# A change to a kernel

A Trainium2 kernel in raw Bass. Each change is traced through the code before it is run; then its result is given, and at the end why.

## The inputs

The reference program's inputs, by name, type and shape:

~~~text
dense_ctx: float32 [512, 16]
ids: int32 [512, 27]
tbl_0: float32 [1250, 128]
tbl_1: float32 [1000, 128]
tbl_2: float32 [12500, 128]
tbl_3: float32 [1250, 128]
tbl_4: float32 [125000, 128]
tbl_5: float32 [1000, 128]
tbl_6: float32 [12500, 128]
tbl_7: float32 [1000, 128]
tbl_8: float32 [1000, 128]
tbl_9: float32 [1250, 128]
tbl_10: float32 [1000, 128]
tbl_11: float32 [12500, 128]
tbl_12: float32 [12500, 128]
tbl_13: float32 [12500, 128]
tbl_14: float32 [12500, 128]
tbl_15: float32 [1250, 128]
tbl_16: float32 [1000, 128]
tbl_17: float32 [1000, 128]
tbl_18: float32 [1250, 128]
tbl_19: float32 [12500, 128]
tbl_20: float32 [12500, 128]
tbl_21: float32 [1250, 128]
tbl_22: float32 [1250, 128]
tbl_23: float32 [1250, 128]
tbl_24: float32 [1250, 128]
tbl_25: float32 [1000, 128]
tbl_26: float32 [1250, 128]
W_top1: float32 [367, 512]
b_top1: float32 [512]
W_top2: float32 [512, 256]
b_top2: float32 [256]
W_top3: float32 [256, 1]
~~~

## The kernel

This version passes the check below. Parts that the changes do not touch are left out, as marked.

~~~python
from contextlib import ExitStack
import concourse.bass as bass
import concourse.mybir as mybir
import numpy as np
FP32 = mybir.dt.float32
FP32R = mybir.dt.float32r
INT32 = mybir.dt.int32
INT16 = mybir.dt.int16
ALU = mybir.AluOpType
ACT = mybir.ActivationFunctionType
P = 128
BATCH = 512
DIM = 128
ROWS = [1250, 1000, 12500, 1250, 125000, 1000, 12500, 1000, 1000, 1250, 1000, 12500, 12500, 12500,
        12500, 1250, 1000, 1000, 1250, 12500, 12500, 1250, 1250, 1250, 1250, 1000, 1250]
NF = len(ROWS)
DENSE = 16
H1, H2 = 512, 256
TILES = BATCH // P
NS = 10
SMALLEST = sorted(range(NF), key=lambda f: (ROWS[f], f))[:NS]
FULL = 4
SELECTED = SMALLEST[:2] + SMALLEST[8:] + SMALLEST[2:8]
LOOKED_UP = [f for f in range(NF) if f not in SELECTED]
SLOTS = LOOKED_UP + SELECTED
NL = len(LOOKED_UP)
CHUNKS = [-(-ROWS[f] // P) for f in SELECTED]
MAX_CHUNKS = max(CHUNKS)
SIZES = sorted(set(CHUNKS))
TABLE_SLOTS = NS - FULL
SLOT_CHUNKS = [max(CHUNKS[r::TABLE_SLOTS]) for r in range(TABLE_SLOTS)]
SLOT_AT = [sum(SLOT_CHUNKS[:r]) * DIM for r in range(TABLE_SLOTS + 1)]
PART = BATCH // 2
UNITS = [((k,), 0, BATCH) for k in range(FULL)]
UNITS += [((k, k + 1), h * PART, PART) for h in range(2) for k in range(FULL, NS, 2)]
NU = len(UNITS)
EARLY_UNITS = FULL + (NS - FULL) // 2
UNIT_PIECES = [[(k, c) for k in tables for c in range(0, CHUNKS[k], BATCH // count)]
               for tables, _, count in UNITS]
FIRST_PIECE = [sum(map(len, UNIT_PIECES[:u])) for u in range(NU + 1)]
ACT_PIECES = 2
DVE_PIECES = [FIRST_PIECE[u] + p for u in range(NU) for p in range(len(UNIT_PIECES[u]) - ACT_PIECES)]
DISTANCES = [sum(ACT_PIECES * BATCH // count for *_, count in UNITS[:u]) for u in range(NU + 1)]
FIRST_DVE = [FIRST_PIECE[u] - ACT_PIECES * u for u in range(NU + 1)]
FIRST_UNIT = [min(u for u in range(NU) if k in UNITS[u][0]) for k in range(NS)]
STEPS = [2] + [1] * (NS - 1)
STEPS_BY = [sum(STEPS[:k]) for k in range(NS + 1)]
PER_BANK = 4
NG = -(-NL // PER_BANK)
LOOKUP_GROUPS = [list(range(g * NL // NG, (g + 1) * NL // NG)) for g in range(NG)]
QUAD = 32
SIDE = P // QUAD
GROUPS = P // SIDE
HALF = GROUPS // 2
PARTS = 4
RUN = QUAD // PARTS
LAST = TILES - 1
MIXED = NL // SIDE * SIDE
assert NL - MIXED <= PER_BANK and MIXED // SIDE == PER_BANK
FOURS = MIXED // SIDE
LAST_GROUPS = [(part, 0, FOURS) for part in range(PARTS - 1)] + [(PARTS - 1, 0, FOURS - 1), (PARTS - 1, FOURS - 1, FOURS)]
GROUPS_OF = [NG] * LAST + [1 + len(LAST_GROUPS)]
LOOKUPS_ALL = sum(GROUPS_OF)
PART_READ = [NG * LAST + 2 + max(n for n, group in enumerate(LAST_GROUPS) if group[0] == part) for part in range(PARTS)]
WIDTH = 4
def pack_plan():
    steps, pairs = [], []
    blocks = range(1, NF, WIDTH)
    for b0 in blocks:
        rows = min(WIDTH, NF - b0)
        steps.append(("rectangle", b0, rows, b0))
        pairs += [(a, b) for b in range(b0, b0 + rows) for a in range(b0)]
    for r in range(1, WIDTH):
        inner = [b0 for b0 in blocks if b0 + r < NF]
        steps.append(("triangles", r, len(inner), r))
        pairs += [(b0 + x, b0 + r) for b0 in inner for x in range(r)]
    return steps, pairs
def pair_view(square, kind, at, count, width):
    if kind == "rectangle":
        rows = square[:, at * QUAD:(at + count) * QUAD].rearrange("p (r x) -> p r x", x=QUAD)
        return rows[:, :, 0:width]
    diagonal = WIDTH * (QUAD + 1)
    first = (1 + at) * QUAD + 1
    rows = square[:, first:first + diagonal * count].rearrange("p (i y) -> p i y", y=diagonal)
    return rows[:, :, 0:width]
PACKING, PAIRS = pack_plan()
NPAIRS = NF * (NF - 1) // 2
FEATURES = NPAIRS + DENSE
K1 = -(-FEATURES // P)
K2, K3 = H1 // P, H2 // P
WRITTEN = [sum(count * width for *_, count, width in PACKING[:n]) for n in range(len(PACKING) + 1)]
PACKED_BY = [min(n for n, w in enumerate(WRITTEN) if w >= min((k + 1) * P, NPAIRS)) for k in range(K1)]
ROOM = WIDTH * (QUAD + 1) * -(-NF // WIDTH) + 2 * QUAD + 1
ONEHOT_RING = 8
ACT_RING = 2
RAW_RING = 4
ROWS_RING = 8
WARM_UP = 14
WARM_LAST = 6
IDS_PIECES = [(0, 1), (1, 2), (2, FULL), (FULL, NS)]
IDS_PIECE = [n for n, (a, b) in enumerate(IDS_PIECES) for _ in range(a, b)]
UNIT_LOOKUPS = [1, 0, 1, 1, 1, 1, 2]
def by_part(ids):
    return ids.reshape(TILES, SIDE, PARTS, RUN, -1).transpose(0, 2, 1, 3, 4).reshape(BATCH, -1)
def lookups_of(t, g):
    if t < LAST:
        return LOOKUP_GROUPS[g]
    if g == 0:
        return list(range(MIXED, NL))
    part, first, last = LAST_GROUPS[g - 1]
    return [(part, x) for x in range(first, last)]
def feature_rows():
    at = []
    for a, b in PAIRS:
        i, j = sorted((SLOTS[a], SLOTS[b]))
        at.append(j * (j - 1) // 2 + i)
    return at + list(range(NPAIRS, FEATURES))
def schedule():
    lookups = [(t, g) for t in range(TILES) for g in range(GROUPS_OF[t])]
    order = []
    def transpose(n=1):
        for _ in range(n):
            order.append(("transpose", *lookups.pop(0)))
    def select(u, first=0, last=None):
        order.append(("select", u, first, len(UNIT_PIECES[u]) if last is None else last))
    def steps(t, *names):
        for name, *which in names:
            order.append((name, t, *which))
    def gram(t, *parts):
        order.extend(("gram", t, part) for part in parts)
    def split_for(u):
        order.extend(("split", k) for k in range(NS) if FIRST_UNIT[k] == u)
    def make(u):
        order.append(("make", u))
        order.append(("ready", u))
# ... lines 136 to 163 left out
    steps(0, ("layer2", 0))
    gram(1, 1)
    steps(0, ("layer2", 1))
    transpose()
    gram(1, 2)
    steps(0, ("layer3",))
# ... lines 170 to 178 left out
    transpose()
    steps(1, ("layer1", 0))
    gram(2, 0)
    steps(1, ("layer1", 1))
    gram(2, 1)
    steps(1, ("layer2", 0))
    gram(2, 2)
    transpose()
    steps(1, ("layer2", 1))
    transpose()
    gram(2, 3)
    steps(2, ("pack",))
    steps(1, ("layer3",))
    transpose()
    gram(3, 0)
    gram(3, 1)
    steps(2, ("features",))
    transpose()
    steps(2, ("layer1", 0), ("layer1", 1))
    gram(3, 2)
    transpose()
    steps(2, ("layer2", 0), ("layer2", 1))
    transpose()
    gram(3, 3)
    steps(3, ("pack",))
    steps(2, ("layer3",))
    order.append(("last", LAST))
    assert not lookups
    return order
SCHEDULE = schedule()
def tower(nc, dense, ids, ids_rows, ids_mixed, first_rows, tables, mixed_tables, w1, b1, w2, b2, w3, out):
    with ExitStack() as ctx:
        def sb(name, shape, dt=FP32):
            return ctx.enter_context(nc.sbuf_tensor(name, shape, dt))
        def ps(name, shape):
            return ctx.enter_context(nc.psum_tensor(name, shape, FP32))
        def sem(name):
            return ctx.enter_context(nc.semaphore(name))
        ids_sb = sb("ids_sb", [P, TILES, NL], INT32)
        mixed_sb = sb("mixed_sb", [P, 3, PARTS * MIXED // SIDE], INT32)
        rows_sb = sb("rows_sb", [P, ROWS_RING, PER_BANK, DIM])
        embT = sb("embT", [P, TILES, PARTS, QUAD * NF + QUAD - NF])
        identity = sb("identity", [P, P])
        feats = sb("feats", [P, TILES, K1 * P])
# ... lines 223 to 236 left out
        sums = sb("sums", [P, NF, GROUPS])
        square = sb("square", [P, ROOM])
# ... lines 239 to 244 left out
        gram = ps("gram", [P, 2, BATCH])
# ... lines 246 to 268 left out
        transposed = sem("transposed")
        lookups_read = sem("lookups_read")
        selected_read = sem("selected_read")
        gram_full = sem("gram_full")
        sums_act = sem("sums_act")
        sums_dve = sem("sums_dve")
        square_done = sem("square_done")
        packed = sem("packed")
        featsT_full = sem("featsT_full")
        featsT_done = sem("featsT_done")
        l1_full = sem("l1_full")
        h1_done = sem("h1_done")
        l2_full = sem("l2_full")
        h2_done = sem("h2_done")
        l3_full = sem("l3_full")
        y_done = sem("y_done")
        third_full = sem("third_full")
        third_read = sem("third_read")
        last_feats_full = sem("last_feats_full")
        last_feats_done = sem("last_feats_done")
        last_l1_full = sem("last_l1_full")
        last_h1_act = sem("last_h1_act")
        last_h1_dve = sem("last_h1_dve")
        last_l2_full = sem("last_l2_full")
        last_h2_act = sem("last_h2_act")
        last_h2_dve = sem("last_h2_dve")
        def samples(t0, t1):
            return embT[:, t0:t1, :, 0:QUAD * NF].rearrange("p t i (s f) -> p (t i) s f", f=NF)
        def gram_entries(half):
            return gram[:, half, 0:NF * HALF].rearrange("p (j g) -> p j g", g=HALF)
        def features_bank(t):
            return picked[:, 0, 0:K1 * P] if t == LAST - 1 else mlp[:, 0, 0:K1 * P]
        last_feats = [rowsT[:, 0, 0:P], rowsT[:, 1, 0:P], picked[:, 0, 0:P]]
        last_l1 = [gram[:, 0, 0:P], mlp[:, 1, 0:P], gram[:, 1, 0:P], mlp[:, 0, 0:P]]
        last_l2 = [picked[:, 1, 0:P], rowsT[:, 0, 0:P]]
        last_l3 = rowsT[0:1, 1, 0:P]
        def number_ps(size):
            at = 2 * P + size * MAX_CHUNKS
            return mlp[:, 1, at:at + MAX_CHUNKS]
        SETUP = len(SIZES) + 2
        def step_chunks(k, step):
            n = CHUNKS[k]
            return step * n // STEPS[k], (step + 1) * n // STEPS[k]
        def table_columns(k, first, last):
            at = SLOT_AT[k % TABLE_SLOTS]
            return slice(at + first * DIM, at + last * DIM)
        block = ctx.enter_context(nc.Block())
        @block.sync
        def _(sp):
            def load_ids(n):
                first, last = IDS_PIECES[n]
                sp.dma_start(ids_all[:, first:last, :],
                             ids_rows[first:last, :].unsqueeze(0).broadcast_to([P, last - first, BATCH])
                             ).then_inc(ids_all_in[n], 16)
            def load_table(k):
                n = CHUNKS[k]
                if k >= 2:
                    sp.wait_ge(table_in[(k - 2) % RAW_RING], 16 * ((k - 2) // RAW_RING + 1))
                if k >= RAW_RING:
                    sp.wait_ge(lo_done, STEPS_BY[k - RAW_RING + 1])
                sp.dma_start(raw[:, k % RAW_RING, 0:n * DIM],
                             tables[SELECTED[k]].rearrange("(p c) d -> p (c d)", c=n)
                             ).then_inc(table_in[k % RAW_RING], 16)
            sp.dma_start(ids_sb[:, :, :], ids).then_inc(ids_in, 16)
            load_ids(0)
            sp.wait_ge(ids_in, 16)
# ... lines 335 to 347 left out
            for dst, src in ((w3_sb, w3), (b1_sb, b1), (b2_sb, b2)):
                sp.dma_start(dst[:, :], src).then_inc(small_in, 16)
            sp.dma_start(feats[:, :, NPAIRS:FEATURES], dense.rearrange("(t p) e -> p t e", p=P)).then_inc(dense_in, 16)
            sp.dma_start(w1_sb[:, :, :], w1.rearrange("(k p) n -> p k n", p=P)).then_inc(w1_in, 16)
            sp.dma_start(w2_sb[:, :, :], w2.rearrange("(k p) n -> p k n", p=P)).then_inc(w2_in, 16)
            sp.wait_ge(y_done, TILES)
            sp.dma_start(out.rearrange("n o -> o n"), y_sb[:, :]).then_inc(out_done, 16)
            sp.wait_ge(out_done, 16)
        @block.gpsimd
        def _(pool):
# ... lines 358 to 360 left out
            pool.memset(identity[:, :], 0.0).then_inc(setup, 1)
            pool.wait_ge(setup, len(SIZES) + 1)
            pool.affine_select(out=identity[:, :], in_=identity[:, :], compare_op=ALU.not_equal, fill=1.0,
                               base=0, pattern=[[-1, P]], channel_multiplier=1).then_inc(setup, 1)
# ... lines 365 to 385 left out
        def _(act):
            def split_hi(k):
                act.wait_ge(table_in[k % RAW_RING], 16 * (k // RAW_RING + 1))
                if k >= TABLE_SLOTS:
                    act.wait_ge(piece_used, FIRST_PIECE[FIRST_UNIT[k - TABLE_SLOTS] + 1])
                for step in range(STEPS[k]):
                    first, last = step_chunks(k, step)
                    act.activation(hi[:, table_columns(k, first, last)],
                                   raw[:, k % RAW_RING, first * DIM:last * DIM], ACT.Copy).then_inc(hi_done, 1)
            def read_selected(u):
                tables, first, count = UNITS[u]
                act.wait_ge(piece_used, FIRST_PIECE[u + 1])
                n = len(tables)
                slot = NL + tables[0]
                t0, t1 = first // P, (first + count) // P
                act.activation(samples(t0, t1)[:, :, :, slot:slot + n],
                               picked[:, u % 2, :].rearrange("p (k i s) -> p i s k", k=n, s=QUAD),
                               ACT.Copy).then_inc(selected_read, 1)
            def read_lookups(t, g):
                group = lookups_of(t, g)
                arrived = rowsT[:, (t * NG + g) % 2, 0:len(group) * P]
                act.wait_ge(transposed, t * NG + g + 1)
                if t == LAST and g:
                    part, first, last = LAST_GROUPS[g - 1]
                    act.activation(samples(t, t + 1)[:, part, :, first * SIDE:last * SIDE],
                                   arrived.rearrange("p (f s) -> p s f", s=QUAD),
                                   ACT.Copy).then_inc(lookups_read, 1)
                else:
                    act.activation(samples(t, t + 1)[:, :, :, group[0]:group[-1] + 1],
                                   arrived.rearrange("p (f i s) -> p i s f", i=PARTS, s=QUAD),
                                   ACT.Copy).then_inc(lookups_read, 1)
            def onehots_act(u):
                tables, first, count = UNITS[u]
                r = u % ACT_RING
                act.wait_ge(ids_all_in[IDS_PIECE[tables[-1]]], 16)
                if u >= ACT_RING:
                    act.wait_ge(piece_used, FIRST_PIECE[u - ACT_RING + 1])
                for p in range(ACT_PIECES):
                    k, c = UNIT_PIECES[u][p - ACT_PIECES]
                    size = SIZES.index(CHUNKS[k])
                    for x in range(BATCH // count):
                        column = p * BATCH + x * count
                        act.activation(onehot_act[:, r, column:column + count],
                                       ids_all[:, k, first:first + count], ACT.Abs,
                                       bias=minus[:, size, c + x:c + x + 1]).then_inc(distance_done, 1)
                act.wait_ge(distance_done, DISTANCES[u + 1])
                act.activation(onehot_act[:, r, :], onehot_act[:, r, :], ACT.Relu,
                               bias=1.0, scale=-1.0).then_inc(onehot_act_done, 1)
            act.wait_ge(number_done, len(SIZES))
            for n, chunks in enumerate(SIZES):
                act.activation(minus[:, n, 0:chunks], number[:, n, 0:chunks], ACT.Copy,
                               scale=-1.0).then_inc(negated, 1)
            act.wait_ge(negated, len(SIZES))
            for step in SCHEDULE:
                if step[0] == "split":
                    split_hi(step[1])
                elif step[0] == "make":
                    onehots_act(step[1])
                elif step[0] == "select":
                    _, u, first, last = step
                    if last == len(UNIT_PIECES[u]):
                        read_selected(u)
                elif step[0] == "transpose":
                    read_lookups(step[1], step[2])
                elif step[0] == "gram":
                    _, t, part = step
                    if part == 1:
                        act.wait_ge(gram_full, 2 * t + 1)
                        if t:
                            act.wait_ge(square_done, t)
                        act.activation(sums[:, :, 0:HALF], gram_entries(0), ACT.Copy).then_inc(sums_act, 1)
                elif step[0] == "layer3":
                    t = step[1]
                    act.wait_ge(l3_full, t + 1)
                    act.activation(y_sb[:, t * P:(t + 1) * P], mlp[0:1, 0, 0:P], ACT.Copy).then_inc(y_done, 1)
                elif step[0] == "last":
                    for k in range(K1):
                        act.wait_ge(last_feats_full, k + 1)
                        if k == 0:
                            act.wait_ge(l1_full, 2 * LAST)
                        act.activation(featsT[:, k * P:(k + 1) * P], last_feats[k], ACT.Copy).then_inc(last_feats_done, 1)
                    for m in range(0, K2, 2):
                        act.wait_ge(last_l1_full, m + 1)
                        if m == 0:
                            act.wait_ge(l2_full, K3 * LAST)
                        act.activation(h1T[:, m * P:(m + 1) * P], last_l1[m], ACT.Relu,
                                       bias=b1_sb[:, m:m + 1]).then_inc(last_h1_act, 1)
                    act.wait_ge(last_l2_full, 1)
                    act.activation(h2T[:, 0:P], last_l2[0], ACT.Relu, bias=b2_sb[:, 0:1]).then_inc(last_h2_act, 1)
                elif step[0] == "features":
                    t = step[1]
                    act.wait_ge(featsT_full, t + 1)
                    if t:
                        act.wait_ge(l1_full, 2 * t)
                    act.activation(featsT[:, :], features_bank(t), ACT.Copy).then_inc(featsT_done, 1)
                elif step[0] == "layer1":
                    _, t, half = step
                    if t == 0 and half == 0:
                        act.wait_ge(small_in, 16 * 3)
                    if t and half == 0:
                        act.wait_ge(l2_full, K3 * t)
                    act.wait_ge(l1_full, 2 * t + half + 1)
                    for m in range(2 * half, 2 * half + 2):
                        act.activation(h1T[:, m * P:(m + 1) * P], mlp[:, half, (m % 2) * P:(m % 2 + 1) * P],
                                       ACT.Relu, bias=b1_sb[:, m:m + 1]).then_inc(h1_done, 1)
                elif step[0] == "layer2":
                    _, t, m = step
# ... lines 493 to 498 left out
        def _(dve):
            def subtract(k, first, last):
                return dve.tensor_tensor(lo[:, table_columns(k, first, last)],
                                         raw[:, k % RAW_RING, first * DIM:last * DIM],
                                         hi[:, table_columns(k, first, last)], ALU.subtract)
            def split_lo(k, half):
                if STEPS[k] == 2:
                    dve.wait_ge(hi_done, STEPS_BY[k] + half + 1)
                    subtract(k, *step_chunks(k, half)).then_inc(lo_done, 1)
                elif half == 0:
                    dve.wait_ge(hi_done, STEPS_BY[k] + 1)
                    subtract(k, 0, CHUNKS[k] // 2)
                else:
                    subtract(k, CHUNKS[k] // 2, CHUNKS[k]).then_inc(lo_done, 1)
# ... lines 513 to 529 left out
            def get_ready(u):
                pairs = list(range(0, len(UNIT_PIECES[u]) - ACT_PIECES, 2))
                halves = [(k, half) for k in range(NS) if FIRST_UNIT[k] == u for half in range(2)]
                if u == 0:
                    for p in pairs:
                        onehots(u, p)
                    pairs = []
                while pairs or halves:
                    if halves:
                        split_lo(*halves.pop(0))
                    if pairs:
                        onehots(u, pairs.pop(0))
            dve.wait_ge(setup, len(SIZES))
            for n, chunks in enumerate(SIZES):
                dve.tensor_copy(number[:, n, 0:chunks], number_i[:, n, 0:chunks]).then_inc(number_done, 1)
            for n, chunks in enumerate(SIZES):
                dve.tensor_copy(number_ps(n)[:, 0:chunks], number_i[:, n, 0:chunks]).then_inc(number_ps_done, 1)
            dve.memset(embT[:, :, :, QUAD * NF:], 0.0).then_inc(pad_done, 1)
            dve.memset(feats[:, :, FEATURES:K1 * P], 0.0).then_inc(pad_done, 1)
            dve.wait_ge(number_ps_done, len(SIZES))
            for step in SCHEDULE:
                if step[0] == "ready":
                    get_ready(step[1])
                elif step[0] == "gram":
                    _, t, part = step
                    if t == LAST:
                        if part >= 2:
                            first = part % 2 * RUN
                            dve.wait_ge(third_full if part == 2 else gram_full, 1 if part == 2 else 2 * t + 2)
                            if part == 2:
                                dve.wait_ge(square_done, t)
                            dve.tensor_copy(sums[:, :, part * RUN:(part + 1) * RUN],
                                            gram_entries(1)[:, :, first:first + RUN]
                                            ).then_inc(third_read if part == 2 else sums_dve, 1)
                    elif part == PARTS - 1:
                        dve.wait_ge(gram_full, 2 * t + 2)
                        if t:
                            dve.wait_ge(square_done, t)
                        dve.tensor_copy(sums[:, :, HALF:GROUPS], gram_entries(1)).then_inc(sums_dve, 1)
                elif step[0] == "pack":
                    t = step[1]
                    if t == 0:
                        dve.wait_ge(mixed_in, 32)
                        dve.tensor_tensor(mixed_sb[:, 2, :], mixed_sb[:, 0, :], mixed_sb[:, 1, :], ALU.add
                                          ).then_inc(mixed_done, 1)
                    dve.wait_ge(sums_act, t + 1)
                    dve.wait_ge(sums_dve, t + 1)
                    if t:
                        dve.wait_ge(packed, len(PACKING) * t)
                    dve.transpose(square[:, 0:NF * QUAD], sums[:, :, :].rearrange("p j g -> p (j g)")
                                  ).then_inc(square_done, 1)
                    dve.wait_ge(square_done, t + 1)
                    for at, packing in zip(WRITTEN, PACKING):
                        count, width = packing[2:]
                        dst = feats[:, t, at:at + count * width].rearrange("p (r x) -> p r x", x=width)
                        dve.tensor_copy(dst, pair_view(square, *packing)).then_inc(packed, 1)
                elif step[0] == "last":
                    for m in range(1, K2, 2):
                        dve.wait_ge(last_l1_full, m + 1)
                        dve.tensor_scalar(h1T[:, m * P:(m + 1) * P], last_l1[m], b1_sb[:, m:m + 1], 0.0,
                                          ALU.add, ALU.max).then_inc(last_h1_dve, 1)
                    dve.wait_ge(last_l2_full, 2)
                    dve.tensor_scalar(h2T[:, P:2 * P], last_l2[1], b2_sb[:, 1:2], 0.0,
                                      ALU.add, ALU.max).then_inc(last_h2_dve, 1)
                    dve.wait_ge(l3_full, TILES)
                    dve.tensor_copy(y_sb[:, LAST * P:], last_l3).then_inc(y_done, 1)
        @block.tensor
        def _(pe):
            pe.wait_ge(setup, SETUP)
            for _ in range(WARM_UP):
                pe.matmul(rowsT[:, 1, 0:P], identity[:, :], identity[:, :], start=True, stop=True)
            for step in SCHEDULE:
                if step[0] == "select":
# ... lines 603 to 606 left out
                    for p in range(first, last):
# ... lines 608 to 618 left out
                        for x in range(BATCH // count):
# ... lines 620 to 626 left out
                            if new:
                                pe.wait_ge(lo_done, STEPS_BY[k] + step_of + 1)
                            final = pe.matmul(picked[:, u % 2, at:at + count], lo[:, table_columns(k, c, c + 1)],
                                              ones[:, x * count:(x + 1) * count],
                                              start=False, stop=(c == CHUNKS[k] - 1))
                        final.then_inc(piece_used, 1)
                elif step[0] == "transpose":
                    _, t, g = step
                    n = t * NG + g
                    pe.wait_ge(gathered[t][g], 16 * len(lookups_of(t, g)))
                    if n >= 2:
                        pe.wait_ge(lookups_read, n - 1)
                    for x in range(len(lookups_of(t, g))):
                        last = pe.transpose(rowsT[:, n % 2, x * P:(x + 1) * P],
                                            rows_sb[:, n % ROWS_RING, x, :], identity[:, :])
                    last.then_inc(transposed, 1)
                elif step[0] == "gram":
                    _, t, part = step
                    half, first = part // 2, part % 2 * HALF // 2
                    if part == 0:
                        if t == 0:
                            pe.wait_ge(pad_done, 2)
                        pe.wait_ge(selected_read, EARLY_UNITS if t < 2 else NU)
                        if t < LAST:
                            pe.wait_ge(lookups_read, NG * (t + 1))
                    if t == LAST:
                        pe.wait_ge(lookups_read, PART_READ[part])
                    if t and first == 0:
                        pe.wait_ge(sums_act if half == 0 else sums_dve, t)
                    if t == LAST and part == PARTS - 1:
                        pe.wait_ge(third_read, 1)
                    for g in range(first, first + HALF // 2):
                        for q in range(SIDE):
                            at = (q * RUN + g - first) * NF
                            last = pe.matmul(gram_entries(half)[q * QUAD:(q + 1) * QUAD, :, g],
                                             embT[:, t, part, at:at + QUAD], embT[:, t, part, at:at + NF],
                                             start=True, stop=True)
                    if first:
                        last.then_inc(gram_full, 1)
                    elif t == LAST and part == 2:
                        last.then_inc(third_full, 1)
                elif step[0] == "features":
                    t = step[1]
                    if t == 0:
                        pe.wait_ge(dense_in, 16)
                    if t == 1:
                        pe.wait_ge(y_done, t)
                    for k in range(K1):
                        pe.wait_ge(packed, len(PACKING) * t + PACKED_BY[k])
                        last = pe.transpose(features_bank(t)[:, k * P:(k + 1) * P],
                                            feats[:, t, k * P:(k + 1) * P], identity[:, :])
                    last.then_inc(featsT_full, 1)
                elif step[0] == "layer1":
                    _, t, half = step
                    if t == 0 and half == 0:
                        pe.wait_ge(w1_in, 16)
                    pe.wait_ge(featsT_done, t + 1)
                    if t == LAST - 1 and half == 0:
                        pe.wait_ge(y_done, t)
                    for m in range(2 * half, 2 * half + 2):
                        for k in range(K1):
# ... lines 688 to 690 left out
                elif step[0] == "layer2":
# ... lines 692 to 694 left out
                    for k in range(K2):
                        pe.wait_ge(h1_done, K2 * t + (K2 if m else max(k + 1, 2)))
                        last = pe.matmul(mlp[:, m, 0:P], w2_sb[:, k, m * P:(m + 1) * P],
                                         h1T[:, k * P:(k + 1) * P], start=(k == 0), stop=(k == K2 - 1))
# ... lines 699 to 708 left out
                elif step[0] == "last":
                    pe.wait_ge(lookups_read, LOOKUPS_ALL)
                    for _ in range(WARM_LAST):
                        pe.matmul(last_l3[0:1, :], identity[:, 0:1], identity[:, :], start=True, stop=True)
                    def last_features(k):
                        pe.wait_ge(packed, len(PACKING) * LAST + PACKED_BY[k])
                        pe.transpose(last_feats[k], feats[:, LAST, k * P:(k + 1) * P],
                                     identity[:, :]).then_inc(last_feats_full, 1)
                    last_features(0)
                    last_features(1)
                    for k in range(K1):
                        pe.wait_ge(last_feats_done, k + 1)
                        for m in range(K2):
                            if k == 0:
                                pe.wait_ge((sums_act, h1_done, sums_dve, y_done)[m], (TILES, K2 * LAST, TILES, LAST)[m])
                            done = pe.matmul(last_l1[m], w1_sb[:, k, m * P:(m + 1) * P], featsT[:, k * P:(k + 1) * P],
                                             start=(k == 0), stop=(k == K1 - 1))
                            if k == K1 - 1:
                                done.then_inc(last_l1_full, 1)
                        if k + 2 < K1:
                            last_features(k + 2)
                    for k in range(K2):
                        pe.wait_ge(last_h1_dve if k % 2 else last_h1_act, k // 2 + 1)
                        for m in range(K3):
                            done = pe.matmul(last_l2[m], w2_sb[:, k, m * P:(m + 1) * P], h1T[:, k * P:(k + 1) * P],
                                             start=(k == 0), stop=(k == K2 - 1))
                            if k == K2 - 1:
                                done.then_inc(last_l2_full, 1)
                    for k in range(K3):
                        pe.wait_ge(last_h2_dve if k else last_h2_act, 1)
                        done = pe.matmul(last_l3, w3_sb[:, k:k + 1], h2T[:, k * P:(k + 1) * P],
                                         start=(k == 0), stop=(k == K3 - 1))
                    done.then_inc(l3_full, 1)
def kernel(**inputs):
    import concourse.bacc as bacc
    from concourse.bass_utils import run_bass_kernel_spmd
    def columns(v):
        return np.ascontiguousarray(np.asarray(v).reshape(-1, P).T)
    def table(f):
        rows = np.asarray(inputs[f"tbl_{f}"])
        if f not in SELECTED:
            return np.ascontiguousarray(rows)
        padded = np.zeros((CHUNKS[SELECTED.index(f)] * P, DIM), rows.dtype)
        padded[:ROWS[f]] = rows
        return padded
    w1 = np.asarray(inputs["W_top1"])
    w1_rows = np.zeros((K1 * P, H1), w1.dtype)
    w1_rows[:FEATURES] = w1[feature_rows()]
    ids = np.ascontiguousarray(by_part(np.asarray(inputs["ids"])))
    arrays = {
        "in_dense": np.ascontiguousarray(inputs["dense_ctx"]),
        "in_ids": np.ascontiguousarray(ids[:, LOOKED_UP].reshape(TILES, P, NL).transpose(1, 0, 2)),
        "in_ids_rows": np.ascontiguousarray(ids.T[SELECTED]).view(np.int16).reshape(NS, BATCH, 2)[:, :, 0].copy(),
        **{f"in_tbl_{f}": table(f) for f in range(NF)},
        "in_w1": w1_rows,
        "in_b1": columns(inputs["b_top1"]),
        "in_w2": np.ascontiguousarray(inputs["W_top2"]),
        "in_b2": columns(inputs["b_top2"]),
        "in_w3": columns(inputs["W_top3"]),
    }
    last = ids[LAST * P:, LOOKED_UP[:MIXED]].reshape(PARTS, QUAD, MIXED // SIDE, SIDE)
    firsts = np.cumsum([0] + [ROWS[f] for f in LOOKED_UP[:MIXED - 1]]).reshape(MIXED // SIDE, SIDE).T
    arrays |= {
        "in_ids_mixed": np.ascontiguousarray(last.transpose(3, 1, 0, 2)).reshape(P, -1),
        "in_first_rows": np.ascontiguousarray(np.broadcast_to(
            firsts[:, None, None, :], (SIDE, QUAD, PARTS, MIXED // SIDE))).reshape(P, -1).astype(ids.dtype),
        "in_mixed_tables": np.concatenate([np.asarray(inputs[f"tbl_{f}"]) for f in LOOKED_UP[:MIXED]]),
    }
    nc = bacc.Bacc("TRN2", target_bir_lowering=False, num_devices=1)
    dram = {name: nc.dram_tensor(name, a.shape, mybir.dt.from_np(a.dtype), kind="ExternalInput").ap()
            for name, a in arrays.items()}
    y = nc.dram_tensor("out_y", (BATCH, 1), FP32, kind="ExternalOutput").ap()
    tower(nc, dram["in_dense"], dram["in_ids"], dram["in_ids_rows"], dram["in_ids_mixed"],
          dram["in_first_rows"], [dram[f"in_tbl_{f}"] for f in range(NF)], dram["in_mixed_tables"],
          dram["in_w1"], dram["in_b1"], dram["in_w2"], dram["in_b2"], dram["in_w3"], y)
    return run_bass_kernel_spmd(nc, [arrays], core_ids=[0]).results[0]["out_y"]
~~~

## The check

Each version is built for the chip and then run in the instruction-level simulator with its race detector on. The run must end, and the outputs must be finite and agree with the reference within bounds. A version can fail by a data race, a semaphore race, a deadlock, NaN or inf, wrong values, a read of memory that it has not written, or a refusal by the build. The simulator fills memory that was never written with NaN and refuses most reads of bytes that still belong to an earlier tile. The race detector takes semaphore waits and drains, with what follows from them, as order. Queue order serves between TensorE's matmuls and transposes, except in the row-tile case below; on another engine it does not order a compute instruction's write after an earlier compute instruction's read, whatever the distance. It also counts as data races, when nothing orders them, two engines on one PSUM bank and 32-partition quadrant, reads included; two matmuls from different row tiles of one tiling mode into one bank and quadrant; and two Pool instructions in which different Q7 cores both read or both write the same 16 partitions, the cores being counted from each operand's start partition. A wait on an engine's compute instruction covers its earlier compute instructions. Most reads of SBUF or PSUM bytes last written under another tensor's name are refused, padding included.

## Change 1, to the kernel above

~~~diff
--- before.py
+++ after.py
@@ -58,23 +58,25 @@
 MIXED = NL // SIDE * SIDE
 assert NL - MIXED <= PER_BANK and MIXED // SIDE == PER_BANK
 FOURS = MIXED // SIDE
-LAST_GROUPS = [(part, 0, FOURS) for part in range(PARTS - 1)] + [(PARTS - 1, 0, FOURS - 1), (PARTS - 1, FOURS - 1, FOURS)]
+LAST_GROUPS = [(part, 0, FOURS) for part in range(PARTS - 1)] + [(PARTS - 1, 0, FOURS // 2), (PARTS - 1, FOURS // 2, FOURS)]
 GROUPS_OF = [NG] * LAST + [1 + len(LAST_GROUPS)]
 LOOKUPS_ALL = sum(GROUPS_OF)
-PART_READ = [NG * LAST + 2 + max(n for n, group in enumerate(LAST_GROUPS) if group[0] == part) for part in range(PARTS)]
+PART_READ = [NG * LAST + 2 + n for n in range(len(LAST_GROUPS))]
 WIDTH = 4
 def pack_plan():
     steps, pairs = [], []
     blocks = range(1, NF, WIDTH)
-    for b0 in blocks:
+    for b0 in (21, 17, 25, 13, 9, 5, 1):
         rows = min(WIDTH, NF - b0)
         steps.append(("rectangle", b0, rows, b0))
         pairs += [(a, b) for b in range(b0, b0 + rows) for a in range(b0)]
-    for r in range(1, WIDTH):
+    for r in range(WIDTH - 1, 0, -1):
         inner = [b0 for b0 in blocks if b0 + r < NF]
         steps.append(("triangles", r, len(inner), r))
         pairs += [(b0 + x, b0 + r) for b0 in inner for x in range(r)]
     return steps, pairs
+ROW_RANGES = [(17, NF), (9, 17), (0, 9)]
+PACKED_AFTER = [0, 3, 5, 10]
 def pair_view(square, kind, at, count, width):
     if kind == "rectangle":
         rows = square[:, at * QUAD:(at + count) * QUAD].rearrange("p (r x) -> p r x", x=QUAD)
@@ -193,15 +195,17 @@
     gram(3, 0)
     gram(3, 1)
     steps(2, ("features",))
-    transpose()
     steps(2, ("layer1", 0), ("layer1", 1))
+    transpose()
+    steps(2, ("layer2", 0))
     gram(3, 2)
     transpose()
-    steps(2, ("layer2", 0), ("layer2", 1))
-    transpose()
+    steps(2, ("layer2", 1))
     gram(3, 3)
+    transpose()
+    steps(2, ("layer3",))
+    gram(3, 4)
     steps(3, ("pack",))
-    steps(2, ("layer3",))
     order.append(("last", LAST))
     assert not lookups
     return order
@@ -284,6 +288,8 @@
         y_done = sem("y_done")
         third_full = sem("third_full")
         third_read = sem("third_read")
+        fourth_full = sem("fourth_full")
+        fourth_read = sem("fourth_read")
         last_feats_full = sem("last_feats_full")
         last_feats_done = sem("last_feats_done")
         last_l1_full = sem("last_l1_full")
@@ -294,6 +300,9 @@
         last_h2_dve = sem("last_h2_dve")
         def samples(t0, t1):
             return embT[:, t0:t1, :, 0:QUAD * NF].rearrange("p t i (s f) -> p (t i) s f", f=NF)
+        def last_half(half):
+            rows = embT[:, LAST, PARTS - 1, 0:QUAD * NF].rearrange("p (q g f) -> p q g f", q=SIDE, f=NF)
+            return rows[:, :, half * RUN // 2:(half + 1) * RUN // 2, :]
         def gram_entries(half):
             return gram[:, half, 0:NF * HALF].rearrange("p (j g) -> p j g", g=HALF)
         def features_bank(t):
@@ -406,10 +415,15 @@
                 arrived = rowsT[:, (t * NG + g) % 2, 0:len(group) * P]
                 act.wait_ge(transposed, t * NG + g + 1)
                 if t == LAST and g:
-                    part, first, last = LAST_GROUPS[g - 1]
-                    act.activation(samples(t, t + 1)[:, part, :, first * SIDE:last * SIDE],
-                                   arrived.rearrange("p (f s) -> p s f", s=QUAD),
-                                   ACT.Copy).then_inc(lookups_read, 1)
+                    part = LAST_GROUPS[g - 1][0]
+                    if part < PARTS - 1:
+                        act.activation(samples(t, t + 1)[:, part, :, 0:MIXED],
+                                       arrived.rearrange("p (f s) -> p s f", s=QUAD),
+                                       ACT.Copy).then_inc(lookups_read, 1)
+                    else:
+                        act.activation(last_half(g - PARTS)[:, :, :, 0:MIXED],
+                                       arrived.rearrange("p (f q r) -> p q r f", q=SIDE, r=RUN // 2),
+                                       ACT.Copy).then_inc(lookups_read, 1)
                 else:
                     act.activation(samples(t, t + 1)[:, :, :, group[0]:group[-1] + 1],
                                    arrived.rearrange("p (f i s) -> p i s f", i=PARTS, s=QUAD),
@@ -452,7 +466,7 @@
                     if part == 1:
                         act.wait_ge(gram_full, 2 * t + 1)
                         if t:
-                            act.wait_ge(square_done, t)
+                            act.wait_ge(square_done, len(ROW_RANGES) * t)
                         act.activation(sums[:, :, 0:HALF], gram_entries(0), ACT.Copy).then_inc(sums_act, 1)
                 elif step[0] == "layer3":
                     t = step[1]
@@ -553,18 +567,21 @@
                 elif step[0] == "gram":
                     _, t, part = step
                     if t == LAST:
-                        if part >= 2:
-                            first = part % 2 * RUN
-                            dve.wait_ge(third_full if part == 2 else gram_full, 1 if part == 2 else 2 * t + 2)
-                            if part == 2:
-                                dve.wait_ge(square_done, t)
-                            dve.tensor_copy(sums[:, :, part * RUN:(part + 1) * RUN],
-                                            gram_entries(1)[:, :, first:first + RUN]
-                                            ).then_inc(third_read if part == 2 else sums_dve, 1)
+                        if part == 2:
+                            dve.wait_ge(third_full, 1)
+                            dve.wait_ge(square_done, len(ROW_RANGES) * t)
+                            dve.tensor_copy(sums[:, :, HALF:HALF + RUN], gram_entries(1)[:, :, 0:RUN]
+                                            ).then_inc(third_read, 1)
+                        elif part > 2:
+                            half = part - 3
+                            dve.wait_ge(fourth_full, half + 1)
+                            first = half * RUN // 2
+                            dve.tensor_copy(sums[:, :, HALF + RUN + first:HALF + RUN + first + RUN // 2],
+                                            gram_entries(half)[:, :, 0:RUN // 2]).then_inc(fourth_read, 1)
                     elif part == PARTS - 1:
                         dve.wait_ge(gram_full, 2 * t + 2)
                         if t:
-                            dve.wait_ge(square_done, t)
+                            dve.wait_ge(square_done, len(ROW_RANGES) * t)
                         dve.tensor_copy(sums[:, :, HALF:GROUPS], gram_entries(1)).then_inc(sums_dve, 1)
                 elif step[0] == "pack":
                     t = step[1]
@@ -573,16 +590,29 @@
                         dve.tensor_tensor(mixed_sb[:, 2, :], mixed_sb[:, 0, :], mixed_sb[:, 1, :], ALU.add
                                           ).then_inc(mixed_done, 1)
                     dve.wait_ge(sums_act, t + 1)
-                    dve.wait_ge(sums_dve, t + 1)
+                    if t < LAST:
+                        dve.wait_ge(sums_dve, t + 1)
+                    else:
+                        dve.wait_ge(third_read, 1)
+                        dve.wait_ge(fourth_read, 2)
                     if t:
                         dve.wait_ge(packed, len(PACKING) * t)
-                    dve.transpose(square[:, 0:NF * QUAD], sums[:, :, :].rearrange("p j g -> p (j g)")
-                                  ).then_inc(square_done, 1)
-                    dve.wait_ge(square_done, t + 1)
-                    for at, packing in zip(WRITTEN, PACKING):
-                        count, width = packing[2:]
-                        dst = feats[:, t, at:at + count * width].rearrange("p (r x) -> p r x", x=width)
-                        dve.tensor_copy(dst, pair_view(square, *packing)).then_inc(packed, 1)
+                    def transpose_rows(n):
+                        first, last = ROW_RANGES[n]
+                        dve.transpose(square[:, first * QUAD:last * QUAD],
+                                      sums[:, first:last, :].rearrange("p j g -> p (j g)")).then_inc(square_done, 1)
+                    def pack_after(n):
+                        dve.wait_ge(square_done, len(ROW_RANGES) * t + n + 1)
+                        for step in range(PACKED_AFTER[n], PACKED_AFTER[n + 1]):
+                            at, (kind, row, count, width) = WRITTEN[step], PACKING[step]
+                            dst = feats[:, t, at:at + count * width].rearrange("p (r x) -> p r x", x=width)
+                            dve.tensor_copy(dst, pair_view(square, kind, row, count, width)).then_inc(packed, 1)
+                    transpose_rows(0)
+                    transpose_rows(1)
+                    pack_after(0)
+                    transpose_rows(2)
+                    pack_after(1)
+                    pack_after(2)
                 elif step[0] == "last":
                     for m in range(1, K2, 2):
                         dve.wait_ge(last_l1_full, m + 1)
@@ -640,9 +670,9 @@
                         last = pe.transpose(rowsT[:, n % 2, x * P:(x + 1) * P],
                                             rows_sb[:, n % ROWS_RING, x, :], identity[:, :])
                     last.then_inc(transposed, 1)
-                elif step[0] == "gram":
+                elif step[0] == "gram" and step[2] < PARTS - (step[1] == LAST):
                     _, t, part = step
-                    half, first = part // 2, part % 2 * HALF // 2
+                    half, first = part // 2, part % 2 * RUN
                     if part == 0:
                         if t == 0:
                             pe.wait_ge(pad_done, 2)
@@ -653,18 +683,30 @@
                         pe.wait_ge(lookups_read, PART_READ[part])
                     if t and first == 0:
                         pe.wait_ge(sums_act if half == 0 else sums_dve, t)
-                    if t == LAST and part == PARTS - 1:
-                        pe.wait_ge(third_read, 1)
-                    for g in range(first, first + HALF // 2):
+                    for g in range(RUN):
                         for q in range(SIDE):
-                            at = (q * RUN + g - first) * NF
-                            last = pe.matmul(gram_entries(half)[q * QUAD:(q + 1) * QUAD, :, g],
+                            at = (q * RUN + g) * NF
+                            last = pe.matmul(gram_entries(half)[q * QUAD:(q + 1) * QUAD, :, first + g],
                                              embT[:, t, part, at:at + QUAD], embT[:, t, part, at:at + NF],
                                              start=True, stop=True)
                     if first:
                         last.then_inc(gram_full, 1)
                     elif t == LAST and part == 2:
                         last.then_inc(third_full, 1)
+                elif step[0] == "gram":
+                    half = step[2] - (PARTS - 1)
+                    pe.wait_ge(lookups_read, PART_READ[step[2]])
+                    if half == 0:
+                        pe.wait_ge(sums_act, TILES)
+                    else:
+                        pe.wait_ge(third_read, 1)
+                    for g in range(RUN // 2):
+                        for q in range(SIDE):
+                            at = (q * RUN + half * RUN // 2 + g) * NF
+                            last = pe.matmul(gram_entries(half)[q * QUAD:(q + 1) * QUAD, :, g],
+                                             embT[:, LAST, PARTS - 1, at:at + QUAD], embT[:, LAST, PARTS - 1, at:at + NF],
+                                             start=True, stop=True)
+                    last.then_inc(fourth_full, 1)
                 elif step[0] == "features":
                     t = step[1]
                     if t == 0:
@@ -720,7 +762,7 @@
                         pe.wait_ge(last_feats_done, k + 1)
                         for m in range(K2):
                             if k == 0:
-                                pe.wait_ge((sums_act, h1_done, sums_dve, y_done)[m], (TILES, K2 * LAST, TILES, LAST)[m])
+                                pe.wait_ge((fourth_read, h1_done, fourth_read, y_done)[m], (1, K2 * LAST, 2, LAST)[m])
                             done = pe.matmul(last_l1[m], w1_sb[:, k, m * P:(m + 1) * P], featsT[:, k * P:(k + 1) * P],
                                              start=(k == 0), stop=(k == K1 - 1))
                             if k == K1 - 1:
@@ -766,12 +808,15 @@
         "in_b2": columns(inputs["b_top2"]),
         "in_w3": columns(inputs["W_top3"]),
     }
-    last = ids[LAST * P:, LOOKED_UP[:MIXED]].reshape(PARTS, QUAD, MIXED // SIDE, SIDE)
-    firsts = np.cumsum([0] + [ROWS[f] for f in LOOKED_UP[:MIXED - 1]]).reshape(MIXED // SIDE, SIDE).T
+    def mixed(v):
+        fours = v.reshape(PARTS, QUAD, FOURS, SIDE).transpose(3, 1, 0, 2)
+        halves = v.reshape(PARTS, SIDE, 2, RUN // 2, 2, 2 * SIDE)[PARTS - 1].transpose(4, 0, 2, 1, 3)
+        return np.concatenate([fours[:, :, :PARTS - 1].reshape(P, -1), halves.reshape(P, -1)], axis=1)
+    last = ids[LAST * P:, LOOKED_UP[:MIXED]]
+    firsts = np.cumsum([0] + [ROWS[f] for f in LOOKED_UP[:MIXED - 1]]).astype(ids.dtype)
     arrays |= {
-        "in_ids_mixed": np.ascontiguousarray(last.transpose(3, 1, 0, 2)).reshape(P, -1),
-        "in_first_rows": np.ascontiguousarray(np.broadcast_to(
-            firsts[:, None, None, :], (SIDE, QUAD, PARTS, MIXED // SIDE))).reshape(P, -1).astype(ids.dtype),
+        "in_ids_mixed": mixed(last),
+        "in_first_rows": mixed(np.broadcast_to(firsts, last.shape)),
         "in_mixed_tables": np.concatenate([np.asarray(inputs[f"tbl_{f}"]) for f in LOOKED_UP[:MIXED]]),
     }
     nc = bacc.Bacc("TRN2", target_bir_lowering=False, num_devices=1)
~~~

### Trace

1. Hunks in order.
 - `LAST_GROUPS`: part 3 splits (0,2),(2,4) instead of (0,3),(3,4). `PART_READ` has five entries.
 - `pack_plan`: rectangles go 21,17,25,13,9,5,1 and triangles 3,2,1. `ROW_RANGES` and `PACKED_AFTER` are added.
 - Schedule tail: transposes and layers of tile 2 move, and `gram(3, 4)` is added.
 - Semaphores `fourth_full` and `fourth_read`; view `last_half` of `embT`.
 - ACT `read_lookups`: last-tile groups 4 and 5 write halves of part 3. `square_done` waits are scaled by 3.
 - DVE gram: parts 3 and 4 copy from PSUM `gram` banks 0 and 1 into `sums`. Pack uses three transposes.
 - PE gram: a new branch for parts 3 and 4 of the last tile. The `last` step's waits change.
 - Host: `mixed` rearranges the ids and first rows.

2. Constants: NF=27, NL=17, MIXED=16, FOURS=4, NG=5, RUN=8, HALF=16, `GROUPS_OF`=[5,5,5,6]. `PART_READ` = 17,18,19,20,21 and the total is 21 lookups. Three transposes are removed from or added to the tail, so the count stays. Counting backwards from the end: (3,5) precedes `gram(3, 4)`, (3,4) precedes `gram(3, 3)`, (3,3) precedes `gram(3, 2)`, and (3,2) precedes `gram(3, 0)`. Needs 17, 18, 19, 20 and 21 are each met by earlier schedule steps.

3. Does the host layout match the ACT view? `v.reshape(4, 4, 2, 4, 2, 8)[3]` has axes q, half, r, fhi, flo. `transpose(4, 0, 2, 1, 3)` gives rows flo·16+q·4+r and columns half·2+fhi, appended after 12 columns: 16 in all, as `mixed_sb` expects. Group 4 has x=0,1 (half 0) and group 5 has x=2,3 (half 1). After the PE transpose, column x·128+flo·16+q·4+r equals f·16+q·4+r, which is `"p (f q r) -> p q r f"`. `last_half(h)[:, :, :, 0:MIXED]` selects g=4h..4h+3, shape [128,4,4,16]. The values land correctly. The gather code is left out; the printed waits use `len(lookups_of(t, g))`, now 2 and 2.

4. Pack order. Rectangles 21, 17 and 25 read rows 17..26, which is range 0. Rectangles 13 and 9 read rows 9..16, range 1. Rectangles 5 and 1 and the triangles need everything, range 2. `PACKED_AFTER` = 0,3,5,10 matches ten steps. Transposes are 320, 256 and 288 wide, whole 32-blocks. For tile t, `square_done` values are 3t+1..3t+3; before writing, `dve.wait_ge(packed, len(PACKING) * t)` covers the old reads. `WRITTEN`, `PACKED_BY` and `feature_rows` derive from the same lists. The inner `step` is local to `pack_after`.

5. Can `sums` be overwritten early? ACT waits for `square_done` 9 at tile 3 and DVE waits for 9 at part 2, so parts 3 and 4 follow on DVE with that wait already passed. Columns 16:24, 24:28 and 28:32 are disjoint, and pack waits for `sums_act` 4, `third_read` 1 and `fourth_read` 2.

6. PSUM banks. `gram(3, 3)` overwrites bank 0 after `pe.wait_ge(sums_act, TILES)`; ACT's copy of parts 0 and 1 is finished. `gram(3, 4)` overwrites bank 1 after `third_read`. `last_l1[0]` waits for `fourth_read` 1 and `last_l1[2]` for 2, whose copies read banks 0 and 1. K is 128, so the matmuls share one row tile.

7. Progress. PE layer2 (2,0) needs `h1_done`, which ACT gives in layer1 before the lookups (3,3). `gram(3, 4)` needs `third_read`; DVE reaches it after pack 2. `gram_full` ends at 7, and the printed waits ask for at most 7. Parts of layer2 and layer3 are left out. No cycle shows.

8. What does `gram(3, 3)` read in `embT`? Question: are all its bytes written after 20 lookups? The stationary operand is `embT[:, LAST, PARTS - 1, at:at + QUAD]`, 32 columns, while a sample has only 27 slots. It therefore takes slots 0..4 of the next sample. With half=0, g=3, q=0: at=3·27=81, columns 81..112. Columns 108..112 are slots 0..4 of sample 4. For q=3: at=27·27=729, columns 729..760, where 756..760 are slots 0..4 of sample 28. The half-1 samples are 4..7 in each q.

9. Who writes slots 0..4 of sample 4, part 3, tile 3? The selected reads write slots 17..26. Last-tile group 0 writes `group[0]:group[-1] + 1` = slot 16. Groups 1..3 write parts 0..2. Group 4 writes `last_half(0)`, samples g=0..3. Only group 5, `last_half(1)`, writes g=4..7, and its PE transpose stands after `gram(3, 3)`. The memset covers only `embT[:, :, :, QUAD * NF:]`, columns 864..868. Tile 3 has its own columns, so no earlier tile left data there. The bytes are unwritten on every schedule.

10. Is it also a race? ACT's group 5 write waits for `transposed` 21, incremented by a PE instruction after the `gram(3, 3)` matmuls, and a wait on an instruction covers earlier ones. So the write is certainly later than the read: no race, only an unwritten read.

11. Was this avoided before? Part 3 waited for 21, so all 32 samples were complete, and sample 31's overrun hit the memset pad. In half 1, g=7 overruns into samples of half 0, or the pad for q=3; both are written. Only half 0, g=3, is exposed, once for each q.

12. Would the values matter? Stationary columns 27..31 give PSUM partitions q·32+27..31. By the Trainium skill's page "TensorE: Matmul & The Clock Gate" a matmul is `lhsT.T @ rhs`, so other output rows stay clean. DVE copies the junk rows into `sums` and transposes them to in-block columns 27..31 of `square`. Rectangles read widths up to 25, and triangles stay at or below column 25 of a block. The final output would therefore be finite and right; the fault is the read itself, with NaN in intermediates.

13. Forecast: host layout, packing, banks and waits hold. The first stop is the q=0, g=3 matmul of `gram(3, 3)`, reading `embT` columns 108..112 of part 3, tile 3, never written by then. It is certain on every schedule. It should be reported as a read of unwritten memory; NaN on the way is the neighbouring label for the same event.

Verdict before the run: it reads memory that it has not written, or goes out of bounds (chance of passing: 6 in 100).

### Result

The version read memory that it had not written, or went out of bounds.

~~~text
RuntimeError: Attempt to read data for sbuf tensor embT (id: 9) accessed memory that's partially uninitialized
~~~

## Trying a fix

Steps 8 and 9 found this fault. The message names `embT` but no offset; the `half` 0, `g` 3 stationary slice matches its partly uninitialized read. The overrun bytes, slots 0..4 of sample 4 in each `q`, need a value before `gram(3, 3)`; clearing them beside the pad keeps the split.

~~~diff
--- before.py
+++ after.py
@@ -561,4 +561,5 @@
             dve.memset(embT[:, :, :, QUAD * NF:], 0.0).then_inc(pad_done, 1)
             dve.memset(feats[:, :, FEATURES:K1 * P], 0.0).then_inc(pad_done, 1)
+            dve.memset(last_half(1)[:, :, 0, 0:QUAD - NF], 0.0).then_inc(pad_done, 1)
             dve.wait_ge(number_ps_done, len(SIZES))
             for step in SCHEDULE:
@@ -676,5 +677,5 @@
                     if part == 0:
                         if t == 0:
-                            pe.wait_ge(pad_done, 2)
+                            pe.wait_ge(pad_done, 3)
                         pe.wait_ge(selected_read, EARLY_UNITS if t < 2 else NU)
                         if t < LAST:
~~~

The memset fills five columns per quarter, and PE waits for `pad_done` 3 before its first gram. Group 5's later ACT write follows through `transposed` 21, which PE increments after both that wait and the `gram(3, 3)` reads. Selected writes start at slot 17 and touch none of these bytes. The new risks are the count, a left-out use of `pad_done`, and a second fault in the gather code or the new tail. Chance of passing: 87 in 100.

The patched version passed the check.

The pass confirms that the overrun now reads defined bytes, and that the split, the left-out gather code and the new tail hold under this check; the patched version was not run on a chip. It gives `gram(3, 3)` written bytes to read and keeps both halves. Packing never takes the results of those bytes, so the output is the same with or without the memset, and the patch only quiets the check. The price is one more memset, which PE already awaits at `gram(0, 0)` although only `gram(3, 3)` needs it. The raised `pad_done` count was not tested alone. No other printed operand needs mending.

## Why change 1 failed

The deciding rule comes from the check: memory must be written before it is read.

In the passing kernel the same overrun was protected by `PART_READ` 21 for part 3, when all its samples were complete, with the pad behind sample 31.

On a chip the extra columns would fill only PSUM rows 27..31 of each quadrant, and packing stops at block column 25 of `square`. Only the checker objects (chip not run).

The trace in hindsight. The forecast was right, by the right cause. Steps 8 and 9 decided it, and the recount agrees. Step 4 is false in "Rectangles 5 and 1 and the triangles need everything": rectangles 5 and 1 read rows 5..8 and 1..4, all within range 2; the triangles alone span all ranges. The placement after range 2 stands. Step 2 is false in "Three transposes are removed from or added to the tail": the diff removes two and adds two, so the count does stay. Step 7 left parts of layer2 and layer3 open, and step 3 the gather; the patched version's pass settles these under this check. It is also consistent with step 12's claim that packing ignores the extra rows, though the bytes in question are now zeros. No second fault showed.

To carry over. When a tile's producer is split so that a consumer may start on half of it, compute the last byte each operand reads, padding beyond the logical row included, and check that its writer comes before the new, lower wait.
